# A change to a kernel

A Trainium2 kernel in raw Bass for eight cores. Each change is traced through the code before it is run; then its result is given, and at the end why.

## The inputs

From the reference program:

~~~python
kernel_name = 'mk_dlrm_tower_d1_rec_r8_aa4b4a'
~~~

The reference program's inputs, by name, type and shape, before any split over the cores:

~~~text
dense_ctx: float32 [1024, 16]
ids: int32 [1024, 32]
tbl_0: float32 [12500, 32]
tbl_1: float32 [1000, 32]
tbl_2: float32 [125000, 32]
tbl_3: float32 [1250, 32]
tbl_4: float32 [125000, 32]
tbl_5: float32 [1250, 32]
tbl_6: float32 [1000, 32]
tbl_7: float32 [1250, 32]
tbl_8: float32 [1000, 32]
tbl_9: float32 [125000, 32]
tbl_10: float32 [125000, 32]
tbl_11: float32 [125000, 32]
tbl_12: float32 [1000, 32]
tbl_13: float32 [12500, 32]
tbl_14: float32 [1250, 32]
tbl_15: float32 [12500, 32]
tbl_16: float32 [125000, 32]
tbl_17: float32 [12500, 32]
tbl_18: float32 [12500, 32]
tbl_19: float32 [12500, 32]
tbl_20: float32 [12500, 32]
tbl_21: float32 [1000, 32]
tbl_22: float32 [12500, 32]
tbl_23: float32 [1000, 32]
tbl_24: float32 [12500, 32]
tbl_25: float32 [1250, 32]
tbl_26: float32 [12500, 32]
tbl_27: float32 [1000, 32]
tbl_28: float32 [1250, 32]
tbl_29: float32 [1250, 32]
tbl_30: float32 [1250, 32]
tbl_31: float32 [1250, 32]
W_top1: float32 [272, 512]
b_top1: float32 [512]
W_top2: float32 [512, 256]
b_top2: float32 [256]
W_top3: float32 [256, 1]
L0_rec_filter_0: float32 [1, 1024, 128]
L0_rec_filter_1: float32 [1, 4096, 128]
~~~

## The kernel

This version passes the check below.

~~~python
from contextlib import ExitStack
import numpy as np
import concourse.bass as bass
from concourse import mybir
P = 128
F32 = mybir.dt.float32
F32R = mybir.dt.float32r
I32 = mybir.dt.int32
U32 = mybir.dt.uint32
ALU = mybir.AluOpType
ACT = mybir.ActivationFunctionType
AX = mybir.AxisListType.X
CORES = 8
BATCH = 1024
FIELDS = 32
DIM = 32
UNITS = 128
DENSE = 16
HID1, HID2 = 512, 256
ROWS = BATCH // CORES
GATHER_ROWS = P // FIELDS
GATHERS = ROWS // GATHER_ROWS
SLABS = 8
SLAB_ROWS = ROWS // SLABS
SLAB_GATHERS = SLAB_ROWS // GATHER_ROWS
COLS = SLAB_ROWS * DIM
TILES = COLS // P
TILE_DIM = DIM // TILES
SHIFTS = P // FIELDS
EARLY = 2
FULL = FIELDS // 2 // SHIFTS
LAST = FULL
LAST_FIELDS = FIELDS // 2
CHUNKS = FULL + 1
PAIR_COLS = FULL * P + LAST_FIELDS
BLOCKS = 3
BLOCK_K = BLOCKS * FIELDS
TWO = 2
FOLDS = FULL + TWO
GROUP = 4
TILE_STEPS = FIELDS // GROUP
STEPS = TILES * TILE_STEPS
MIX_BANKS = 6
ROLES = ["ADADADAD", "ADADAADA"] * 2
FIRST_ROLES = ["ADADADAD"] * 3 + ["ADADAADA"]
LAST_ROLES = ["ADADADAD", "ADADADAD", "ADADADDD", "ADADADAD"]
LAST_ADDS = 1
PROD_TILES = 4
MAX_A = max(r.count("A") for r in FIRST_ROLES + ROLES + LAST_ROLES)
EARLY_GATHERS = 5 * SLAB_GATHERS
ALL_TILES = SLABS * TILES
LAST_TILE = ALL_TILES - 1
def roles(tile):
    of_slab = FIRST_ROLES if tile < TILES else ROLES if tile < ALL_TILES - TILES else LAST_ROLES
    return of_slab[tile % TILES]
def a_steps(tile):
    return [k for k, r in enumerate(roles(tile)) if r == "A"]
def d_steps(tile):
    return [k for k, r in enumerate(roles(tile)) if r == "D"]
def prods_before(tile):
    return sum(len(a_steps(i)) for i in range(tile))
def macs_before(tile):
    return sum(len(d_steps(i)) for i in range(tile)) * GROUP
def sums_before(tile):
    return sum(len(a_steps(i)) - 1 for i in range(tile))
LEAD = {
    "x0": [29],
    "pairs": [50, 46, 42, 38, 34], "last high": [31], "last low": [29],
    "layer 1": [26, 23, 20, 17, 15], "finish": [12], "low": [11], "sum": [-7],
}
EARLY_LEAD = {
    1: LEAD | {"x0": [32], "multiply": [32, 31, 30, 29, 28], "copy": [30, 28, 26, 24, 22],
               "transpose": [28, 26, 24, 22, 20], "layer 1": [17, 16, 15, 14, 13], "finish": [9], "low": [8],
               "sum": [-17], "pairs": [], "last high": [], "last low": []},
}
LATER_LEAD = LEAD | {"multiply": [], "copy": [], "transpose": []}
FIRST_SUM_AT = 9
SUM2_AT, FIRST_SUM2_AT = 26, 10
ADD_AT, ADD_LAG = 3, 3
WARM_UP = 36
HALVES = 2
HALF_COLS = COLS // HALVES
HALF_TILES = TILES // HALVES
HALF_ROWS = SLAB_ROWS // HALVES
HALF_GATHERS = SLAB_GATHERS // HALVES
HALF_DIM = DIM // HALF_TILES
GROUPS = HALVES + SLABS - 1
VECTOR_COPIES = [1, 3]
W1_HIGH = [3, 5, 6]
W1_LOW = [2, 4, 5]
W0_LAST_AT = 3
W0_HIGH_AT, W0_LOW_AT = 8, 17
MLP_EARLY = [2, 1, 1]
W1_FIRST, W1_EARLY = 1, 4
def offsets_of_tables(rows):
    first = np.cumsum([0] + rows[:-1])
    return np.tile(first, GATHER_ROWS).astype(np.int32)[:, None]
def fold_rows():
    a, b = np.full((2, P, FOLDS), -1)
    for t in range(FOLDS):
        if t < FULL:
            m, s = np.divmod(np.arange(P), SHIFTS)
            other = (m + s + SHIFTS * t) % FIELDS
            used = np.full(P, True)
        else:
            block, which, m = np.unravel_index(np.arange(P), (P // FIELDS, TWO, LAST_FIELDS))
            other = m + LAST_FIELDS
            used = (block < BLOCKS) & (which == t - FULL)
        a[used, t] = (other * FIELDS + m)[used]
        mirrored = used & (other != m)
        b[mirrored, t] = (m * FIELDS + other)[mirrored]
    return a, b
def block_ones():
    column = np.arange(P)[:, None]
    return np.concatenate([column // TILE_DIM == np.arange(SLAB_ROWS), column // HALF_DIM == np.arange(HALF_ROWS)],
                          axis=1).astype(np.float32)
def column_rows():
    order = np.arange(ROWS).reshape(SLABS, SLAB_GATHERS, GATHER_ROWS)
    first = order[0].reshape(HALVES, HALF_GATHERS, GATHER_ROWS).transpose(0, 2, 1)
    return np.concatenate([first.reshape(-1), order[1:].transpose(0, 2, 1).reshape(-1)])
def group_of(tile):
    return tile // HALF_TILES if tile < TILES else HALVES - 1 + tile // TILES
def copied_by(n, half, t):
    if n > 0:
        return "scalar", HALVES * (CHUNKS - len(VECTOR_COPIES)) + (n - 1) * CHUNKS + t + 1
    mine = [c for c in range(CHUNKS) if (c in VECTOR_COPIES) == (t in VECTOR_COPIES)]
    return "vector" if t in VECTOR_COPIES else "scalar", half * len(mine) + mine.index(t) + 1
def turned_before(n):
    return 0 if n <= 0 else (HALVES + n - 1) * CHUNKS
def wait(engine, semaphore, count):
    if count > 0:
        engine.wait_ge(semaphore, count)
def due(step, work):
    for n in range(1, SLABS):
        for part, lead in enumerate(EARLY_LEAD.get(n, LATER_LEAD)[work]):
            if n * STEPS - lead == step and (work != "pairs" or part < chunks(n)):
                if not work.startswith("last") or has_last(n):
                    yield n, part
def has_last(n):
    return n >= EARLY and (n - EARLY) % TWO == 0
def chunks(n):
    return CHUNKS if has_last(n) else FULL
def pairs_before(n):
    return sum(chunks(m) for m in range(EARLY, n))
def lasts_before(n):
    return sum(has_last(m) for m in range(EARLY, n))
def cur1_before(n):
    return 0 if n <= 0 else HALVES + n - 1
def bank_taken(step):
    tile, k = divmod(step, TILE_STEPS)
    if k in a_steps(tile):
        return "A", prods_before(tile) + a_steps(tile).index(k) + 1
    return "D", macs_before(tile) + (d_steps(tile).index(k) + 1) * GROUP
def build_program(nc, dense_t, ids_t, table, fold_a_in, fold_b_in, w1_in, ones_in,
                  top1_in, top1_d_in, bias1_in, top2_in, bias2_in, top3_in, out):
    ctx = ExitStack()
    with ctx:
        def sb(name, shape, dt=F32):
            return ctx.enter_context(nc.sbuf_tensor(name, shape, dt))
        def ps(name):
            return ctx.enter_context(nc.psum_tensor(name, [P, 512], F32))
        def sem(name):
            return ctx.enter_context(nc.semaphore(name))
        ids_sb = sb("ids_sb", [P, GATHERS + 1], I32)
        idx = sb("idx", [P, GATHERS], I32)
        land = sb("land", [P, GATHERS, DIM])
        x0 = sb("x0", [P, SLABS - EARLY, TILES, FIELDS])
        x0_twice = sb("x0_twice", [P, EARLY, TILES, 2 * FIELDS])
        turning = sb("turning", [P, TILES, PAIR_COLS])
        ident = sb("ident", [P, P])
        base = sb("base", [P, 2, COLS])
        window = sb("window", [P, 2, FULL, COLS])
        base_last = sb("base_last", [BLOCK_K, 2, COLS])
        window_last = sb("window_last", [BLOCK_K, 2, COLS])
        pairs = sb("pairs", [P, 2, CHUNKS, COLS])
        pairs_last = sb("pairs_last", [BLOCK_K, COLS], F32R)
        fold_a = sb("fold_a", [P, FOLDS, UNITS])
        fold_b = sb("fold_b", [P, FOLDS, UNITS])
        tail_a = sb("tail_a", [LAST_FIELDS, UNITS])
        tail_b = sb("tail_b", [LAST_FIELDS, UNITS])
        w0 = sb("w0", [P, FOLDS, UNITS])
        w0_tail = sb("w0_tail", [LAST_FIELDS, UNITS])
        w0_last = sb("w0_last", [BLOCK_K, TWO, UNITS], F32R)
        cur1 = sb("cur1", [P, COLS])
        cur1_hi = sb("cur1_hi", [P, 2, COLS], F32R)
        cur1_lo = sb("cur1_lo", [P, 2, COLS], F32R)
        w1_hi = sb("w1_hi", [P, FIELDS * UNITS], F32R)
        w1_lo = sb("w1_lo", [P, FIELDS * UNITS], F32R)
        prod = sb("prod", [P, PROD_TILES, MAX_A, GROUP * UNITS])
        w1_raw = prod[:, 2:4, :, :].rearrange("p t a c -> p (t a c)")
        part = sb("part", [P, 2, GROUP * UNITS])
        folded = sb("folded", [P, 2 * UNITS])
        cur2 = sb("cur2", [P, 2, UNITS])
        acc2 = sb("acc2", [P, 2, UNITS])
        ones = sb("ones", [P, SLAB_ROWS + HALF_ROWS])
        sum1 = sb("sum1", [P, ROWS])
        sum2 = sb("sum2", [P, ROWS])
        dense = sb("dense", [DENSE, ROWS])
        top1 = sb("top1", [P, 2, HID1])
        top1_d = sb("top1_d", [DENSE, HID1])
        top2 = sb("top2", [P, HID1 // P, HID2])
        top3 = sb("top3", [P, HID2 // P])
        bias1 = sb("bias1", [P, HID1 // P])
        bias2 = sb("bias2", [P, HID2 // P])
        h1 = sb("h1", [P, HID1 // P, ROWS])
        h2 = sb("h2", [P, HID2 // P, ROWS])
        y_sb = sb("y_sb", [1, ROWS])
        mix = [ps(f"mix{i}") for i in range(MIX_BANKS)]
        layer1_ps = ps("layer1_ps")
        sums_ps = ps("sums_ps")
        acc2_ps = sums_ps[:, ROWS:ROWS + UNITS]
        scratch = nc.dram_tensor("fields_scratch", (SLABS, 2 * FIELDS, COLS), F32, kind="Internal").ap()
        ids_loaded = sem("ids_loaded")
        idx_ready = sem("idx_ready")
        gathered_half = [sem(f"gathered_half{i}") for i in range(HALVES)]
        gathered = [None] + [sem(f"gathered{n}") for n in range(1, SLABS)]
        scratch_written = [sem(f"scratch_written{n}") for n in range(SLABS)]
        window_loaded = [sem(f"window_loaded{n}") for n in range(SLABS)]
        last_loaded = [sem(f"last_loaded{n}") for n in range(SLABS)]
        w1_loaded = [sem(f"w1_loaded{k}") for k in range(TILE_STEPS)]
        fold_loaded = sem("fold_loaded")
        last_fold_loaded = sem("last_fold_loaded")
        ones_loaded = sem("ones_loaded")
        mlp_loaded = sem("mlp_loaded")
        ident_steps = sem("ident_steps")
        w0_ready = sem("w0_ready")
        w0_high = sem("w0_high")
        w0_low = sem("w0_low")
        w1_high = sem("w1_high")
        w1_low = sem("w1_low")
        x0_twice_ready = sem("x0_twice_ready")
        x0_ready = sem("x0_ready")
        multiplied = sem("multiplied")
        transposed = sem("transposed")
        copied_scalar = sem("copied_scalar")
        copied_vector = sem("copied_vector")
        pairs_ready = sem("pairs_ready")
        last_high = sem("last_high")
        last_low = sem("last_low")
        layer1_done = sem("layer1_done")
        cur1_ready = sem("cur1_ready")
        lo_ready = sem("lo_ready")
        sum1_ready = sem("sum1_ready")
        mix_done = sem("mix_done")
        prods_done = sem("prods_done")
        macs_done = sem("macs_done")
        sums_done = sem("sums_done")
        folds_done = sem("folds_done")
        last_folded = sem("last_folded")
        last_summed = sem("last_summed")
        acc2_added = sem("acc2_added")
        sum2_done = sem("sum2_done")
        sum2_ready = sem("sum2_ready")
        mlp_done = sem("mlp_done")
        h1_scalar = sem("h1_scalar")
        h1_vector = sem("h1_vector")
        h2_scalar = sem("h2_scalar")
        h2_vector = sem("h2_vector")
        y_ready = sem("y_ready")
        stored = sem("stored")
        block = ctx.enter_context(nc.Block())
        STEP_COLS = GROUP * UNITS
        row, slab = COLS, 2 * FIELDS * COLS
        N_MLP = 7
        def by_tile(ap):
            return ap.rearrange("p (j b d) -> p b j d", b=SLAB_ROWS, d=TILE_DIM)
        def by_row(ap):
            return ap.rearrange("p (b j d) -> p b j d", j=TILES, d=TILE_DIM)
        def mlp_bank(c):
            return mix[(SLABS * STEPS + c) % MIX_BANKS]
        def half_cols(half):
            return slice(half * HALF_COLS, (half + 1) * HALF_COLS)
        def half_by_tile(ap):
            return ap.rearrange("p (j b d) -> p b j d", b=HALF_ROWS, d=HALF_DIM)
        def half_by_row(ap):
            return ap.rearrange("p (b j d) -> p b j d", b=HALF_ROWS, d=HALF_DIM)
        def half_bank(half):
            return (layer1_ps if half == 0 else sums_ps)[:, 0:HALF_COLS]
        def landing(half, t):
            return mix[(half * CHUNKS + t) % MIX_BANKS][:, 0:HALF_COLS]
        def tiles_of(n, half):
            return slice(half * HALF_TILES, (half + 1) * HALF_TILES) if n == 0 else slice(0, TILES)
        def scale_of(n, j, h):
            return x0_twice[:, n, j, h:h + 1] if n < EARLY else x0[:, n - EARLY, j, h:h + 1]
        def x0_pairs(n, half, t):
            tiles = tiles_of(n, half)
            count = tiles.stop - tiles.start
            first = (n * TILES + tiles.start) * 2 * FIELDS
            row_of = [EARLY * TILES * 2 * FIELDS, P]
            by_tiles = [2 * FIELDS, count]
            if t < FULL:
                one = bass.AP(x0_twice, first, [row_of, by_tiles, [1, FIELDS], [0, SHIFTS]])
                other = bass.AP(x0_twice, first + SHIFTS * t, [row_of, by_tiles, [1, FIELDS], [1, SHIFTS]])
                to = turning[:, tiles, t * P:(t + 1) * P].rearrange("p j (m s) -> p j m s", s=SHIFTS)
            else:
                one = bass.AP(x0_twice, first, [row_of, by_tiles, [1, LAST_FIELDS]])
                other = bass.AP(x0_twice, first + LAST_FIELDS, [row_of, by_tiles, [1, LAST_FIELDS]])
                to = turning[:, tiles, FULL * P:]
            return to, one, other
        @block.sync
        def _(sp):
            sp.dma_start(ids_sb[:], ids_t).then_inc(ids_loaded, 16)
            sp.dma_start(fold_a[:, 0:FULL, :], fold_a_in[:, 0:FULL, :]).then_inc(fold_loaded, 16)
            sp.dma_start(tail_a[:], fold_a_in[0:LAST_FIELDS, FULL, :]).then_inc(fold_loaded, 16)
            def read_w1(k):
                cols = slice(k * STEP_COLS, (k + 1) * STEP_COLS)
                sp.dma_start(w1_raw[:, cols], w1_in[k, :, :]).then_inc(w1_loaded[k], 16)
            def write_fields(n):
                sp.wait_ge(gathered[n], 16 * SLAB_GATHERS)
                for copy in range(2):
                    rows = scratch[n, copy * FIELDS:(copy + 1) * FIELDS, :]
                    sp.dma_start(rows.rearrange("f (r g d) -> r f g d", r=GATHER_ROWS, d=DIM),
                                 land[:, n * SLAB_GATHERS:(n + 1) * SLAB_GATHERS, :]
                                 ).then_inc(scratch_written[n], 16)
            def fields(n, first, *dims):
                return bass.AP(scratch.tensor, n * slab + first * row, [*dims, [1, COLS]])
            def read_windows(n):
                sp.wait_ge(scratch_written[n], 16 * 2)
                wait(sp, pairs_ready, pairs_before(n - 1))
                sp.dma_start(base[:, n % 2, :],
                             fields(n, 0, [row, FIELDS], [0, SHIFTS])).then_inc(window_loaded[n], 16)
                for t in range(FULL):
                    sp.dma_start(window[:, n % 2, t, :],
                                 fields(n, SHIFTS * t, [row, FIELDS], [row, SHIFTS])).then_inc(window_loaded[n], 16)
            def read_last(n):
                two = [0 if n + 1 == SLABS else slab, TWO]
                if n + 1 < SLABS:
                    sp.wait_ge(scratch_written[n + 1], 16 * 2)
                for to, first in ((base_last, 0), (window_last, LAST_FIELDS)):
                    for block in range(BLOCKS):
                        sp.dma_start(to[block * FIELDS:(block + 1) * FIELDS, n // TWO % 2, :],
                                     fields(n, first, two, [row, LAST_FIELDS])).then_inc(last_loaded[n], 16)
            for k in range(W1_FIRST, W1_EARLY):
                read_w1(k)
            sp.wait_ge(gathered_half[0], 16 * HALF_GATHERS)
            for k in range(W1_EARLY, TILE_STEPS):
                read_w1(k)
            sp.dma_start(fold_a[:, FULL:, :], fold_a_in[:, FULL:, :]).then_inc(last_fold_loaded, 16)
            sp.dma_start(fold_b[:, FULL:, :], fold_b_in[:, FULL:, :]).then_inc(last_fold_loaded, 16)
            sp.dma_start(ones[:], ones_in).then_inc(ones_loaded, 16)
            for n in range(EARLY, SLABS):
                if has_last(n):
                    write_fields(n)
                read_windows(n)
                if has_last(n):
                    if n + 1 < SLABS:
                        write_fields(n + 1)
                    read_last(n)
                if n == EARLY:
                    sp.dma_start(dense[:], dense_t).then_inc(mlp_loaded, 16)
                    sp.dma_start(top1[:], top1_in).then_inc(mlp_loaded, 16)
                    sp.dma_start(top1_d[:], top1_d_in).then_inc(mlp_loaded, 16)
                    sp.dma_start(top2[:], top2_in).then_inc(mlp_loaded, 16)
                    sp.dma_start(top3[:], top3_in).then_inc(mlp_loaded, 16)
                    sp.dma_start(bias1[:], bias1_in).then_inc(mlp_loaded, 16)
                    sp.dma_start(bias2[:], bias2_in).then_inc(mlp_loaded, 16)
            sp.wait_ge(y_ready, 1)
            sp.dma_start(out, y_sb[:]).then_inc(stored, 16)
            sp.wait_ge(stored, 16)
        @block.gpsimd
        def _(pool):
            def gather(g):
                nc.gpsimd.indirect_dma_start(
                    out=land[:, g, :], out_offset=None, in_=table,
                    in_offset=bass.IndirectOffsetOnAxis(ap=idx[:, g:g + 1].bitcast(U32), axis=0),
                ).then_inc(gathered_half[g // HALF_GATHERS] if g < SLAB_GATHERS else gathered[g // SLAB_GATHERS], 16)
            def add_product(tile, i):
                products = len(a_steps(tile))
                mine = [prod[:, tile % PROD_TILES, a, :] for a in range(products)]
                total = part[:, tile % 2, :]
                if i == 0:
                    wait(pool, folds_done, 2 * (tile - 2) + 1)
                else:
                    pool.wait_ge(sums_done, sums_before(tile) + i)
                if i + 2 < products:
                    pool.wait_ge(prods_done, prods_before(tile) + i + 3)
                    nc.gpsimd.tensor_tensor(total, mine[1] if i == 0 else total, mine[i + 2],
                                            ALU.add).then_inc(sums_done, 1)
                else:
                    pool.wait_ge(macs_done, macs_before(tile + 1))
                    nc.gpsimd.tensor_tensor(total, total, mine[0], ALU.add).then_inc(sums_done, 1)
            def fold(tile, i):
                if i == 0:
                    wait(pool, folds_done, 2 * tile)
                    pool.wait_ge(sums_done, sums_before(tile + 1))
                    nc.gpsimd.tensor_tensor(folded[:], part[:, tile % 2, 0:2 * UNITS], part[:, tile % 2, 2 * UNITS:],
                                            ALU.add).then_inc(folds_done, 1)
                else:
                    pool.wait_ge(folds_done, 2 * tile + 1)
                    wait(pool, acc2_added, tile - 1)
                    nc.gpsimd.tensor_tensor(cur2[:, tile % 2, :], folded[:, 0:UNITS], folded[:, UNITS:],
                                            ALU.add).then_inc(folds_done, 1)
            def add_up(tile):
                additions = len(a_steps(tile)) - 1
                for i in range(additions):
                    add_product(tile, i)
                    if tile > 0 and i < 2:
                        fold(tile - 1, i)
            def add_up_last():
                for i in range(2):
                    fold(LAST_TILE - 1, i)
                for i in range(LAST_ADDS):
                    add_product(LAST_TILE, i)
            nc.gpsimd.memset(ident[:], 0.0).then_inc(ident_steps, 1)
            pool.wait_ge(ident_steps, 1)
            nc.gpsimd.affine_select(out=ident[:], in_=ident[:], compare_op=ALU.not_equal, fill=1.0,
                                    base=0, pattern=[[-1, P]], channel_multiplier=1).then_inc(ident_steps, 1)
            pool.wait_ge(ids_loaded, 16)
            nc.gpsimd.tensor_tensor(idx[:], ids_sb[:, 0:GATHERS],
                                    ids_sb[:, GATHERS:GATHERS + 1].to_broadcast([P, GATHERS]),
                                    ALU.add).then_inc(idx_ready, 1)
            pool.wait_ge(idx_ready, 1)
            for g in range(EARLY_GATHERS):
                gather(g)
            for tile in range(LAST_TILE):
                add_up(tile)
                if EARLY_GATHERS + tile < GATHERS:
                    gather(EARLY_GATHERS + tile)
            add_up_last()
        @block.scalar
        def _(act):
            act.dma_start(fold_b[:, 0:FULL, :], fold_b_in[:, 0:FULL, :]).then_inc(fold_loaded, 16)
            act.dma_start(tail_b[:], fold_b_in[0:LAST_FIELDS, FULL, :]).then_inc(fold_loaded, 16)
            for k in range(W1_FIRST):
                cols = slice(k * STEP_COLS, (k + 1) * STEP_COLS)
                act.dma_start(w1_raw[:, cols], w1_in[k, :, :]).then_inc(w1_loaded[k], 16)
            def round_w1(k):
                cols = slice(k * STEP_COLS, (k + 1) * STEP_COLS)
                act.wait_ge(w1_loaded[k], 16)
                nc.scalar.activation(w1_hi[:, cols], w1_raw[:, cols], ACT.Copy).then_inc(w1_high, 1)
            def round_w0():
                act.wait_ge(w0_ready, 3)
                nc.scalar.activation(w0_last[:], w0[0:BLOCK_K, FULL:, :], ACT.Copy).then_inc(w0_high, 1)
            def multiply(n, s):
                j, k = divmod(s, TILE_STEPS)
                tile = n * TILES + j
                i = a_steps(tile).index(k)
                if s == a_steps(tile)[0] and n >= EARLY:
                    act.wait_ge(x0_ready, n - EARLY + 1)
                if i == 0:
                    before = tile - PROD_TILES
                    wait(act, sums_done, sums_before(before + 1))
                act.wait_ge(mix_done, n * STEPS + s + 1)
                for u in range(GROUP):
                    cols = slice(u * UNITS, (u + 1) * UNITS)
                    h = k * GROUP + u
                    op = nc.scalar.activation(prod[:, tile % PROD_TILES, i, cols],
                                              mix[(n * STEPS + s) % MIX_BANKS][:, cols],
                                              ACT.Copy, scale=scale_of(n, j, h))
                op.then_inc(prods_done, 1)
            def round_last(n):
                act.wait_ge(pairs_ready, pairs_before(n) + CHUNKS)
                wait(act, layer1_done, cur1_before(n) if n > EARLY else 0)
                nc.scalar.activation(pairs_last[:], pairs[0:BLOCK_K, n % 2, LAST, :], ACT.Copy).then_inc(last_high, 1)
            def copy_pairs(n, half, t):
                act.wait_ge(transposed, turned_before(n) + half * CHUNKS + t + 1)
                k = P if t < FULL else LAST_FIELDS
                cols, came = (half_cols(half), landing(half, t)) if n == 0 else (slice(0, COLS), layer1_ps[:])
                nc.scalar.activation(pairs[0:k, n, t, cols], came[0:k, :], ACT.Copy).then_inc(copied_scalar, 1)
            def finish_first(half):
                came = half_bank(half)
                act.wait_ge(layer1_done, half + 1)
                nc.scalar.activation(cur1_hi[:, 0, half_cols(half)], came, ACT.Relu)
                nc.scalar.activation(half_by_row(cur1[:, half_cols(half)]), half_by_tile(came),
                                     ACT.Relu).then_inc(cur1_ready, 1)
            def finish_layer1(n):
                act.wait_ge(layer1_done, cur1_before(n) + 1)
                wait(act, mix_done, (n - 1) * STEPS)
                nc.scalar.activation(cur1_hi[:, n % 2, :], layer1_ps[:], ACT.Relu)
                act.wait_ge(sum1_ready, n)
                nc.scalar.activation(by_row(cur1[:]), by_tile(layer1_ps[:]), ACT.Relu).then_inc(cur1_ready, 1)
            rounded = 0
            for half in range(HALVES):
                for k in range(rounded, W1_HIGH[half]):
                    round_w1(k)
                rounded = W1_HIGH[half]
                if half > 0:
                    finish_first(half - 1)
                for t in range(CHUNKS):
                    if t not in VECTOR_COPIES:
                        copy_pairs(0, half, t)
            for k in range(rounded, W1_HIGH[HALVES]):
                round_w1(k)
            finish_first(HALVES - 1)
            for k in range(W1_HIGH[HALVES], TILE_STEPS):
                round_w1(k)
            for n in range(SLABS):
                for s in range(STEPS):
                    if s % TILE_STEPS in a_steps(n * TILES + s // TILE_STEPS):
                        multiply(n, s)
                    if n * STEPS + s == W0_HIGH_AT:
                        round_w0()
                    for later, t in due(n * STEPS + s, "copy"):
                        copy_pairs(later, 0, t)
                    for later, _ in due(n * STEPS + s, "last high"):
                        round_last(later)
                    for later, _ in due(n * STEPS + s, "finish"):
                        finish_layer1(later)
            act.wait_ge(sum2_done, GROUPS)
            nc.scalar.activation(sum2[:], sums_ps[:, 0:ROWS], ACT.Copy).then_inc(sum2_ready, 1)
            act.wait_ge(mlp_loaded, 16 * N_MLP)
            for c in range(0, HID1 // P, 2):
                act.wait_ge(mlp_done, c + 1)
                nc.scalar.activation(h1[:, c, :], mlp_bank(c)[:, 0:ROWS], ACT.Relu,
                                     bias=bias1[:, c:c + 1]).then_inc(h1_scalar, 1)
            act.wait_ge(mlp_done, HID1 // P + 1)
            nc.scalar.activation(h2[:, 0, :], mlp_bank(HID1 // P)[:, 0:ROWS], ACT.Relu,
                                 bias=bias2[:, 0:1]).then_inc(h2_scalar, 1)
            act.wait_ge(mlp_done, HID1 // P + HID2 // P + 1)
            nc.scalar.activation(y_sb[:], layer1_ps[0:1, 0:ROWS], ACT.Copy).then_inc(y_ready, 1)
        @block.vector
        def _(dve):
            def low_w1(k):
                cols = slice(k * STEP_COLS, (k + 1) * STEP_COLS)
                dve.wait_ge(w1_high, k + 1)
                nc.vector.tensor_tensor(w1_lo[:, cols], w1_raw[:, cols], w1_hi[:, cols].bitcast(F32),
                                        ALU.subtract).then_inc(w1_low, 1)
            def low_w0():
                dve.wait_ge(w0_high, 1)
                low = slice(2 * FIELDS, 3 * FIELDS)
                nc.vector.tensor_tensor(w0_last[low, :, :], w0[low, FULL:, :], w0_last[low, :, :].bitcast(F32),
                                        ALU.subtract).then_inc(w0_low, 1)
            def transpose_twice(n, half):
                if n == 0:
                    dve.wait_ge(gathered_half[half], 16 * HALF_GATHERS)
                else:
                    dve.wait_ge(gathered[n], 16 * SLAB_GATHERS)
                tiles = tiles_of(n, half)
                mine = land[:, n * SLAB_GATHERS + tiles.start:n * SLAB_GATHERS + tiles.stop, :]
                mine = mine.rearrange("p g (j d) -> p j g d", j=tiles.stop - tiles.start)
                for copy in range(2):
                    nc.vector.transpose(x0_twice[:, n, tiles, copy * FIELDS:(copy + 1) * FIELDS],
                                        mine).then_inc(x0_twice_ready, 1)
            def transpose_x0(n):
                if n < EARLY:
                    transpose_twice(n, 0)
                    return
                dve.wait_ge(gathered[n], 16 * SLAB_GATHERS)
                mine = land[:, n * SLAB_GATHERS:(n + 1) * SLAB_GATHERS, :]
                nc.vector.transpose(x0[:, n - EARLY, :, :],
                                    mine.rearrange("p g (j d) -> p j g d", j=TILES)).then_inc(x0_ready, 1)
            def multiply_columns(n, half, t):
                if t == 0:
                    dve.wait_ge(x0_twice_ready, 2 * (half + 1 if n == 0 else cur1_before(n) + 1))
                    wait(dve, transposed, turned_before(n))
                to, one, other = x0_pairs(n, half, t)
                nc.vector.tensor_tensor(to, one, other, ALU.mult).then_inc(multiplied, 1)
            def copy_first_pairs(half, t):
                dve.wait_ge(transposed, half * CHUNKS + t + 1)
                nc.vector.tensor_copy(pairs[:, 0, t, half_cols(half)], landing(half, t)).then_inc(copied_vector, 1)
            def multiply_pairs(n, i):
                if i == 0:
                    dve.wait_ge(window_loaded[n], 16 * (FULL + 1))
                    dve.wait_ge(layer1_done, cur1_before(n - 1))
                if i < FULL:
                    nc.vector.tensor_tensor(by_tile(pairs[:, n % 2, i, :]), by_row(window[:, n % 2, i, :]),
                                            by_row(base[:, n % 2, :]), ALU.mult).then_inc(pairs_ready, 1)
                else:
                    dve.wait_ge(last_loaded[n], 16 * 2 * BLOCKS)
                    two = n // TWO % 2
                    wait(dve, last_low, lasts_before(n))
                    nc.vector.tensor_tensor(by_tile(pairs[0:BLOCK_K, n % 2, LAST, :]), by_row(window_last[:, two, :]),
                                            by_row(base_last[:, two, :]), ALU.mult).then_inc(pairs_ready, 1)
            def split_last(n):
                dve.wait_ge(last_high, lasts_before(n) + 1)
                low = slice(FIELDS, 2 * FIELDS)
                nc.vector.tensor_tensor(pairs_last[low, :], pairs[low, n % 2, LAST, :],
                                        pairs_last[low, :].bitcast(F32), ALU.subtract).then_inc(last_low, 1)
            def split_first(half):
                cols = half_cols(half)
                dve.wait_ge(cur1_ready, half + 1)
                nc.vector.scalar_tensor_tensor(cur1_lo[:, 0, cols], half_bank(half), 0.0,
                                               cur1_hi[:, 0, cols].bitcast(F32),
                                               ALU.max, ALU.subtract).then_inc(lo_ready, 1)
            def split_low(n):
                dve.wait_ge(cur1_ready, cur1_before(n + 1))
                wait(dve, mix_done, (n - 1) * STEPS)
                nc.vector.scalar_tensor_tensor(cur1_lo[:, n % 2, :], layer1_ps[:], 0.0,
                                               cur1_hi[:, n % 2, :].bitcast(F32),
                                               ALU.max, ALU.subtract).then_inc(lo_ready, 1)
            def sum_layer1(n):
                dve.wait_ge(cur1_ready, cur1_before(n + 1))
                nc.vector.tensor_reduce(sum1[:, n * SLAB_ROWS:(n + 1) * SLAB_ROWS],
                                        cur1[:].rearrange("p (b d) -> p b d", d=DIM), AX,
                                        ALU.add).then_inc(sum1_ready, 1)
            def multiply_add(n, s):
                j, k = divmod(s, TILE_STEPS)
                tile = n * TILES + j
                i = d_steps(tile).index(k)
                if s == d_steps(tile)[0] and n >= EARLY:
                    dve.wait_ge(x0_ready, n - EARLY + 1)
                if i == 0:
                    dve.wait_ge(prods_done, prods_before(tile) + 1)
                dve.wait_ge(mix_done, n * STEPS + s + 1)
                for u in range(GROUP):
                    cols = slice(u * UNITS, (u + 1) * UNITS)
                    h = k * GROUP + u
                    so_far = prod[:, tile % PROD_TILES, 0, cols]
                    if i > 0:
                        dve.wait_ge(macs_done, macs_before(tile) + (i - 1) * GROUP + u + 1)
                    nc.vector.scalar_tensor_tensor(so_far, mix[(n * STEPS + s) % MIX_BANKS][:, cols],
                                                   scale_of(n, j, h), so_far,
                                                   ALU.mult, ALU.add).then_inc(macs_done, 1)
            def add_tile(tile):
                group = group_of(tile)
                first = tile == 0 or group_of(tile - 1) < group
                last = tile == LAST_TILE or group_of(tile + 1) > group
                so_far = acc2_ps
                to = acc2[:, group % 2, :] if last or tile == LAST_TILE - 1 else acc2_ps
                if tile == LAST_TILE:
                    dve.wait_ge(last_summed, 1)
                    cur2_tile = layer1_ps[:, 0:UNITS]
                    so_far = to
                else:
                    dve.wait_ge(folds_done, 2 * (tile + 1))
                    cur2_tile = cur2[:, tile % 2, :]
                if first:
                    wait(dve, sum2_done, group)
                    nc.vector.tensor_scalar(to, cur2_tile, 0.0, None, ALU.max).then_inc(acc2_added, 1)
                else:
                    dve.wait_ge(acc2_added, tile)
                    nc.vector.scalar_tensor_tensor(to, cur2_tile, 0.0, so_far, ALU.max, ALU.add).then_inc(acc2_added, 1)
            def fold_last():
                added = part[:, LAST_TILE % 2, :]
                dve.wait_ge(sums_done, sums_before(LAST_TILE) + LAST_ADDS)
                dve.wait_ge(folds_done, 2 * LAST_TILE)
                nc.vector.tensor_tensor(folded[:], added[:, 0:2 * UNITS], added[:, 2 * UNITS:],
                                        ALU.add).then_inc(last_folded, 1)
                dve.wait_ge(last_folded, 1)
                nc.vector.tensor_tensor(cur2[:, LAST_TILE % 2, :], folded[:, 0:UNITS], folded[:, UNITS:],
                                        ALU.add).then_inc(last_folded, 1)
            def fold_filter(parts):
                nc.vector.tensor_tensor(w0[:, parts, :], fold_a[:, parts, :], fold_b[:, parts, :],
                                        ALU.add).then_inc(w0_ready, 1)
            dve.wait_ge(fold_loaded, 16 * 4)
            fold_filter(slice(0, FULL))
            nc.vector.tensor_tensor(w0_tail[:], tail_a[:], tail_b[:], ALU.add).then_inc(w0_ready, 1)
            lowered = 0
            for half in range(HALVES):
                for k in range(lowered, W1_LOW[half]):
                    low_w1(k)
                lowered = W1_LOW[half]
                transpose_twice(0, half)
                for t in range(CHUNKS):
                    multiply_columns(0, half, t)
                if half > 0:
                    split_first(half - 1)
                for t in VECTOR_COPIES:
                    copy_first_pairs(half, t)
            for k in range(lowered, W1_LOW[HALVES]):
                low_w1(k)
            split_first(HALVES - 1)
            for k in range(W1_LOW[HALVES], TILE_STEPS):
                low_w1(k)
            for n in range(SLABS):
                for s in range(STEPS):
                    j, k = divmod(s, TILE_STEPS)
                    tile = n * TILES + j
                    if k in d_steps(tile):
                        multiply_add(n, s)
                    if k == ADD_AT and tile >= ADD_LAG:
                        add_tile(tile - ADD_LAG)
                    for later, _ in due(n * STEPS + s, "x0"):
                        transpose_x0(later)
                    if n * STEPS + s == W0_LAST_AT:
                        dve.wait_ge(last_fold_loaded, 32)
                        fold_filter(slice(FULL, FOLDS))
                    if n * STEPS + s == W0_LOW_AT:
                        low_w0()
                    if n * STEPS + s == FIRST_SUM_AT:
                        sum_layer1(0)
                    for later, t in due(n * STEPS + s, "multiply"):
                        multiply_columns(later, 0, t)
                    for later, i in due(n * STEPS + s, "pairs"):
                        multiply_pairs(later, i)
                    for later, _ in due(n * STEPS + s, "last low"):
                        split_last(later)
                    for later, _ in due(n * STEPS + s, "low"):
                        split_low(later)
                    for later, _ in due(n * STEPS + s, "sum"):
                        sum_layer1(later)
            for tile in range(ALL_TILES - ADD_LAG, LAST_TILE - 1):
                add_tile(tile)
            fold_last()
            add_tile(LAST_TILE - 1)
            add_tile(LAST_TILE)
            for c in range(1, HID1 // P, 2):
                dve.wait_ge(mlp_done, c + 1)
                nc.vector.tensor_scalar(h1[:, c, :], mlp_bank(c)[:, 0:ROWS], bias1[:, c:c + 1], 0.0,
                                        ALU.add, ALU.max).then_inc(h1_vector, 1)
            dve.wait_ge(mlp_done, HID1 // P + 2)
            nc.vector.tensor_scalar(h2[:, 1, :], mlp_bank(HID1 // P + 1)[:, 0:ROWS], bias2[:, 1:2], 0.0,
                                    ALU.add, ALU.max).then_inc(h2_vector, 1)
        @block.tensor
        def _(pe):
            def wait_copied(n, half, t):
                who, count = copied_by(n, half, t)
                pe.wait_ge(copied_vector if who == "vector" else copied_scalar, count)
            def transpose_columns(n, half, t):
                pe.wait_ge(multiplied, turned_before(n) + half * CHUNKS + t + 1)
                if n > 0 and t == 0:
                    pe.wait_ge(lo_ready, cur1_before(n))
                elif n > 0:
                    wait_copied(n, half, t - 1)
                elif half * CHUNKS + t >= MIX_BANKS:
                    wait_copied(0, 0, half * CHUNKS + t - MIX_BANKS)
                tiles = tiles_of(n, half)
                came = landing(half, t) if n == 0 else layer1_ps[:]
                k = P if t < FULL else LAST_FIELDS
                for i in range(tiles.stop - tiles.start):
                    op = nc.tensor.transpose(came[0:k, i * P:(i + 1) * P],
                                             turning[:, tiles.start + i, t * P:t * P + k], ident[:])
                op.then_inc(transposed, 1)
            def filter0(t):
                return w0[:, t, :] if t < FULL else w0_tail[:]
            def first_layer1(half, t):
                wait_copied(0, half, t)
                k = P if t < FULL else LAST_FIELDS
                op = nc.tensor.matmul(half_bank(half), filter0(t), pairs[0:k, 0, t, half_cols(half)],
                                      start=(t == 0), stop=(t == LAST))
                if t == LAST:
                    op.then_inc(layer1_done, 1)
            def layer1(n, t):
                if n < EARLY:
                    if t == 0:
                        wait_copied(n, 0, LAST)
                    k = P if t < FULL else LAST_FIELDS
                    op = nc.tensor.matmul(layer1_ps[:], filter0(t), pairs[0:k, n, t, :], start=(t == 0), stop=(t == LAST))
                    if t == LAST:
                        op.then_inc(layer1_done, 1)
                    return
                if t == 0:
                    pe.wait_ge(lo_ready, cur1_before(n))
                if t < FULL:
                    pe.wait_ge(pairs_ready, pairs_before(n) + t + 1)
                    nc.tensor.matmul(layer1_ps[:], filter0(t), pairs[:, n % 2, t, :], start=(t == 0), stop=False)
                else:
                    pe.wait_ge(last_low, lasts_before(n + 1))
                    nc.tensor.matmul(layer1_ps[:], w0_last[:, (n - EARLY) % TWO, :], pairs_last[:],
                                     start=False, stop=True).then_inc(layer1_done, 1)
            def layer2(n, s):
                j, k = divmod(s, TILE_STEPS)
                step = n * STEPS + s
                if n == 0 and k == 0 and j % HALF_TILES == 0:
                    pe.wait_ge(lo_ready, j // HALF_TILES + 1)
                elif s == 0:
                    pe.wait_ge(lo_ready, cur1_before(n + 1))
                if n == 0 and j == 0:
                    pe.wait_ge(w1_low, k + 1)
                if step >= MIX_BANKS:
                    who, count = bank_taken(step - MIX_BANKS)
                    pe.wait_ge(prods_done if who == "A" else macs_done, count)
                bank = mix[step % MIX_BANKS]
                hi, lo = cur1_hi[:, n % 2, j * P:(j + 1) * P], cur1_lo[:, n % 2, j * P:(j + 1) * P]
                cols = slice(k * STEP_COLS, (k + 1) * STEP_COLS)
                nc.tensor.matmul(bank[:], hi, w1_hi[:, cols], start=True, stop=False)
                nc.tensor.matmul(bank[:], hi, w1_lo[:, cols], start=False, stop=False)
                nc.tensor.matmul(bank[:], lo, w1_hi[:, cols], start=False, stop=True).then_inc(mix_done, 1)
            def sum_layer2(group):
                if group < HALVES:
                    tiles, rows, first, count = (group + 1) * HALF_TILES, ones[:, SLAB_ROWS:], group * HALF_ROWS, HALF_ROWS
                else:
                    slab = group - HALVES + 1
                    tiles, rows, first, count = (slab + 1) * TILES, ones[:, 0:SLAB_ROWS], slab * SLAB_ROWS, SLAB_ROWS
                pe.wait_ge(acc2_added, tiles)
                nc.tensor.matmul(sums_ps[:, first:first + count], acc2[:, group % 2, :], rows,
                                 start=True, stop=True).then_inc(sum2_done, 1)
            pe.wait_ge(ident_steps, 2)
            for _ in range(WARM_UP):
                nc.tensor.transpose(sums_ps[:, 0:P], ident[:], ident[:])
            for half in range(HALVES):
                for t in range(CHUNKS):
                    transpose_columns(0, half, t)
                if half == 0:
                    pe.wait_ge(w0_ready, 2)
                for t in range(CHUNKS):
                    first_layer1(half, t)
            for n in range(SLABS):
                for s in range(STEPS):
                    for later, t in due(n * STEPS + s, "transpose"):
                        transpose_columns(later, 0, t)
                    for later, t in due(n * STEPS + s, "layer 1"):
                        if later == EARLY and t == 0:
                            pe.wait_ge(w0_low, 1)
                        layer1(later, t)
                    if n == 1 and s == FIRST_SUM2_AT:
                        pe.wait_ge(ones_loaded, 16)
                        sum_layer2(0)
                    if n > 0 and s == SUM2_AT:
                        sum_layer2(HALVES - 2 + n)
                    layer2(n, s)
            def mlp1(c, part, weights, moving):
                return nc.tensor.matmul(mlp_bank(c)[:, 0:ROWS], weights, moving, start=(part == 0), stop=(part == 2))
            def begin_mlp1(chunks):
                for c in chunks:
                    who, count = bank_taken(SLABS * STEPS - MIX_BANKS + c)
                    pe.wait_ge(prods_done if who == "A" else macs_done, count)
                    mlp1(c, 0, top1[:, 0, hidden1[c]], sum1[:])
                    mlp1(c, 1, top1_d[:, hidden1[c]], dense[:])
            def sum_last_tile():
                products, total = len(a_steps(LAST_TILE)), layer1_ps[:, 0:UNITS]
                slots = [*range(LAST_ADDS + 2, products), 0]
                for i in slots:
                    if i > 0:
                        pe.wait_ge(prods_done, prods_before(LAST_TILE) + i + 1)
                    for u in range(GROUP):
                        if i == 0:
                            pe.wait_ge(macs_done, macs_before(ALL_TILES) - GROUP + u + 1)
                        nc.tensor.matmul(total, ident[:], prod[:, LAST_TILE % PROD_TILES, i, u * UNITS:(u + 1) * UNITS],
                                         start=(i == slots[0] and u == 0), stop=False)
                pe.wait_ge(last_folded, 2)
                nc.tensor.matmul(total, ident[:], cur2[:, LAST_TILE % 2, :],
                                 start=False, stop=True).then_inc(last_summed, 1)
            hidden1 = [slice(c * P, (c + 1) * P) for c in range(HID1 // P)]
            pe.wait_ge(mlp_loaded, 16 * N_MLP)
            pe.wait_ge(sum1_ready, SLABS)
            pe.wait_ge(lo_ready, cur1_before(SLABS))
            begun = np.cumsum([0] + MLP_EARLY)
            begin_mlp1(range(begun[0], begun[1]))
            sum_last_tile()
            begin_mlp1(range(begun[1], begun[2]))
            sum_layer2(GROUPS - 1)
            begin_mlp1(range(begun[2], begun[3]))
            pe.wait_ge(sum2_ready, 1)
            for c, units in enumerate(hidden1):
                mlp1(c, 2, top1[:, 1, units], sum2[:]).then_inc(mlp_done, 1)
            pe.wait_ge(prods_done, prods_before(ALL_TILES))
            pe.wait_ge(macs_done, macs_before(ALL_TILES))
            for i in range(HID1 // P):
                pe.wait_ge(h1_scalar if i % 2 == 0 else h1_vector, i // 2 + 1)
                for c in range(HID2 // P):
                    op = nc.tensor.matmul(mlp_bank(HID1 // P + c)[:, 0:ROWS], top2[:, i, c * P:(c + 1) * P], h1[:, i, :],
                                          start=(i == 0), stop=(i == HID1 // P - 1))
                    if i == HID1 // P - 1:
                        op.then_inc(mlp_done, 1)
            for i in range(HID2 // P):
                pe.wait_ge(h2_scalar if i == 0 else h2_vector, 1)
                op = nc.tensor.matmul(layer1_ps[0:1, 0:ROWS], top3[:, i:i + 1], h2[:, i, :],
                                      start=(i == 0), stop=(i == HID2 // P - 1))
            op.then_inc(mlp_done, 1)
def kernel(**inputs):
    import concourse.bacc as bacc
    from concourse.bass_utils import run_bass_kernel_spmd
    tables = [np.asarray(inputs[f"tbl_{f}"]) for f in range(FIELDS)]
    ids = np.asarray(inputs["ids"]).reshape(CORES, GATHERS, GATHER_ROWS, FIELDS)
    ids = ids.transpose(0, 2, 3, 1).reshape(CORES, P, GATHERS)
    offsets = np.broadcast_to(offsets_of_tables([len(t) for t in tables]), (CORES, P, 1))
    ids = np.concatenate([ids, offsets], axis=2)
    order = column_rows()
    dense = np.asarray(inputs["dense_ctx"]).reshape(CORES, ROWS, DENSE)[:, order].transpose(0, 2, 1)
    filter0 = np.asarray(inputs["L0_rec_filter_0"])[0]
    filter0 = np.concatenate([filter0, np.zeros((1, UNITS), filter0.dtype)])
    fold_a, fold_b = fold_rows()
    filter1 = np.asarray(inputs["L0_rec_filter_1"]).reshape(FIELDS, UNITS, UNITS)
    top1 = np.asarray(inputs["W_top1"])
    shared = {
        "table": np.concatenate(tables),
        "fold_a": filter0[fold_a],
        "fold_b": filter0[fold_b],
        "w1": filter1.transpose(1, 0, 2).reshape(UNITS, TILE_STEPS, GROUP * UNITS).transpose(1, 0, 2),
        "ones": block_ones(),
        "top1": top1[:2 * P].reshape(2, P, HID1).transpose(1, 0, 2),
        "top1_dense": top1[2 * P:],
        "bias1": np.asarray(inputs["b_top1"]).reshape(HID1 // P, P).T,
        "top2": np.asarray(inputs["W_top2"]).reshape(HID1 // P, P, HID2).transpose(1, 0, 2),
        "bias2": np.asarray(inputs["b_top2"]).reshape(HID2 // P, P).T,
        "top3": np.asarray(inputs["W_top3"]).reshape(HID2 // P, P).T,
    }
    shared = {name: np.ascontiguousarray(a) for name, a in shared.items()}
    split = {"dense_t": np.ascontiguousarray(dense), "ids_t": np.ascontiguousarray(ids)}
    nc = bacc.Bacc("TRN2", target_bir_lowering=False)
    ap = {}
    for name, a in shared.items():
        ap[name] = nc.dram_tensor(f"in_{name}", a.shape, mybir.dt.from_np(a.dtype), kind="ExternalInput").ap()
    for name, a in split.items():
        ap[name] = nc.dram_tensor(f"in_{name}", a.shape[1:], mybir.dt.from_np(a.dtype), kind="ExternalInput").ap()
    out = nc.dram_tensor("out_y", (1, ROWS), F32, kind="ExternalOutput").ap()
    build_program(nc, ap["dense_t"], ap["ids_t"], ap["table"], ap["fold_a"], ap["fold_b"],
                  ap["w1"], ap["ones"], ap["top1"], ap["top1_dense"], ap["bias1"], ap["top2"], ap["bias2"],
                  ap["top3"], out)
    shared = {f"in_{name}": a for name, a in shared.items()}
    maps = [dict(shared, **{f"in_{name}": a[core] for name, a in split.items()}) for core in range(CORES)]
    result = run_bass_kernel_spmd(nc, maps, core_ids=list(range(CORES)))
    back = np.argsort(order)
    return np.concatenate([result.results[core]["out_y"].reshape(ROWS, 1)[back] for core in range(CORES)])
~~~

## The check

Each version is built for the chip and then run in the instruction-level simulator with its race detector on. The run must end, and the outputs must be finite and agree with the reference within bounds. A version can fail by a data race, a semaphore race, a deadlock, NaN or inf, wrong values, a read of memory that it has not written, or a refusal by the build. The simulator fills memory that was never written with NaN and refuses most reads of bytes that still belong to an earlier tile. The race detector takes semaphore waits and drains, with what follows from them, as order. Queue order serves between TensorE's matmuls and transposes, except in the row-tile case below; on another engine it does not order a compute instruction's write after an earlier compute instruction's read, whatever the distance. It also counts as data races, when nothing orders them, two engines on one PSUM bank and 32-partition quadrant, reads included; two matmuls from different row tiles of one tiling mode into one bank and quadrant; and two Pool instructions in which different Q7 cores both read or both write the same 16 partitions, the cores being counted from each operand's start partition. A wait on an engine's compute instruction covers its earlier compute instructions. Most reads of SBUF or PSUM bytes last written under another tensor's name are refused, padding included.

## Change 1, to the kernel above

~~~diff
--- before.py
+++ after.py
@@ -50,6 +50,8 @@
 EARLY_GATHERS = 5 * SLAB_GATHERS
 ALL_TILES = SLABS * TILES
 LAST_TILE = ALL_TILES - 1
+BY_DMA = ALL_TILES - 2
+HALF_SLOTS = 2
 def roles(tile):
     of_slab = FIRST_ROLES if tile < TILES else ROLES if tile < ALL_TILES - TILES else LAST_ROLES
     return of_slab[tile % TILES]
@@ -61,8 +63,11 @@
     return sum(len(a_steps(i)) for i in range(tile))
 def macs_before(tile):
     return sum(len(d_steps(i)) for i in range(tile)) * GROUP
+def additions(tile):
+    products = len(a_steps(tile))
+    return products - HALF_SLOTS - 1 if tile < BY_DMA else products - 1
 def sums_before(tile):
-    return sum(len(a_steps(i)) - 1 for i in range(tile))
+    return sum(additions(i) for i in range(tile))
 LEAD = {
     "x0": [29],
     "pairs": [50, 46, 42, 38, 34], "last high": [31], "last low": [29],
@@ -244,6 +249,7 @@
         mix_done = sem("mix_done")
         prods_done = sem("prods_done")
         macs_done = sem("macs_done")
+        slots_added = [sem(f"slots_added{i}") for i in range(2)]
         sums_done = sem("sums_done")
         folds_done = sem("folds_done")
         last_folded = sem("last_folded")
@@ -390,15 +396,31 @@
                     wait(pool, acc2_added, tile - 1)
                     nc.gpsimd.tensor_tensor(cur2[:, tile % 2, :], folded[:, 0:UNITS], folded[:, UNITS:],
                                             ALU.add).then_inc(folds_done, 1)
-            def add_up(tile):
-                additions = len(a_steps(tile)) - 1
-                for i in range(additions):
-                    add_product(tile, i)
-                    if tile > 0 and i < 2:
-                        fold(tile - 1, i)
+            def add_slots(tile):
+                slots = prod[:, tile % PROD_TILES, 0:2 * HALF_SLOTS, :].rearrange("p a c -> p (a c)")
+                half = HALF_SLOTS * GROUP * UNITS
+                pool.wait_ge(prods_done, prods_before(tile) + 2 * HALF_SLOTS)
+                pool.wait_ge(macs_done, macs_before(tile + 1))
+                nc.gpsimd.dma_start(slots[:, 0:half], slots[:, half:], accum_op=ALU.add
+                                    ).then_inc(slots_added[tile % 2], 16)
+            def add_rest(tile):
+                mine = [prod[:, tile % PROD_TILES, a, :] for a in range(len(a_steps(tile)))]
+                total = part[:, tile % 2, :]
+                pool.wait_ge(slots_added[tile % 2], 16 * (tile // 2 + 1))
+                wait(pool, folds_done, 2 * (tile - 2) + 1)
+                nc.gpsimd.tensor_tensor(total, mine[0], mine[1], ALU.add).then_inc(sums_done, 1)
+                for i, more in enumerate(mine[2 * HALF_SLOTS:]):
+                    pool.wait_ge(prods_done, prods_before(tile) + 2 * HALF_SLOTS + i + 1)
+                    pool.wait_ge(sums_done, sums_before(tile) + i + 1)
+                    nc.gpsimd.tensor_tensor(total, total, more, ALU.add).then_inc(sums_done, 1)
+                for i in range(2):
+                    fold(tile, i)
             def add_up_last():
+                add_rest(BY_DMA - 1)
+                for i in range(additions(BY_DMA)):
+                    add_product(BY_DMA, i)
                 for i in range(2):
-                    fold(LAST_TILE - 1, i)
+                    fold(BY_DMA, i)
                 for i in range(LAST_ADDS):
                     add_product(LAST_TILE, i)
             nc.gpsimd.memset(ident[:], 0.0).then_inc(ident_steps, 1)
@@ -412,8 +434,10 @@
             pool.wait_ge(idx_ready, 1)
             for g in range(EARLY_GATHERS):
                 gather(g)
-            for tile in range(LAST_TILE):
-                add_up(tile)
+            for tile in range(BY_DMA):
+                add_slots(tile)
+                if tile > 0:
+                    add_rest(tile - 1)
                 if EARLY_GATHERS + tile < GATHERS:
                     gather(EARLY_GATHERS + tile)
             add_up_last()
~~~

### Trace

1. The diff in order.
 - Constants: `BY_DMA = 30`, `HALF_SLOTS = 2`.
 - `additions(tile)` feeds `sums_before`, so every `sums_done` count is rescaled.
 - Two new semaphores, `slots_added[0..1]`.
 - `add_up` is replaced by `add_slots` (an accumulating DMA inside `prod`, waiting on `prods_done` and `macs_done`) and `add_rest` (Pool adds into `part`, then both folds).
 - `add_up_last` now covers rest(29), tile 30 by `add_product`, its folds, and one add of tile 31.
 - The main loop runs tiles 0..29: slots(tile), rest(tile-1), gather.

2. Counts. "ADADADAD" has 4 products, "ADADAADA" has 5, tile 30 "ADADADDD" has 3, and tile 31 has 4. `additions` gives 4 → 1, 5 → 2, tile 30 → 2, tile 31 → 3. `add_rest` makes one `sums_done` increment for `mine[0] + mine[1]` and one per element of `mine[4:]`: 1 for four products, 2 for five. Tile 30 makes two through `range(additions(BY_DMA))`. Tile 31 makes `LAST_ADDS` = 1, and `fold_last` waits `sums_before(31) + 1`. The counts agree with the increments.

3. Arithmetic. The slice `prod[:, tile % 4, 0:4, :]` is [128, 4, 512], contiguous per partition, so the rearrange gives [128, 2048] and `half` = 1024. The DMA makes slot0 += slot2 and slot1 += slot3. Then `total` = slot0 + slot1, plus slot 4 when present. That is every product once, with the multiply-adds in slot 0. No tile below 30 has fewer than 4 A steps, so slots 2 and 3 are always written by this tile.

4. Legality. The DMA is issued from GpSimd, fp32 to fp32, SBUF to SBUF, with 128 partitions as dim 0 and 4096-byte rows. The Trainium skill's DMA page gives per-element accumulate to the GpSimd queue only, which is the queue used. Source and destination columns are disjoint and none is named twice. Elements per row are 1024. SBUF does not grow. The semaphore lists total under 100.

5. Are the DMA's inputs finished? `prods_done >= prods_before(tile) + 4` covers ACT's writes to slots 0..3, because ACT increments once per slot after its four activations and a wait covers earlier instructions. `macs_done >= macs_before(tile + 1)` covers DVE's last write to slot 0. For tile 0: prods 4, macs 16. For a five-product tile, ACT may still be writing slot 4; the DMA stops at slot 3, so those bytes are disjoint.

6. Does anything else touch the destination while the accumulate runs? The same page warns that an accumulate beside another access of its bytes loses data. The next writer of the ring slot is ACT for tile+4, which at i == 0 has `wait(act, sums_done, sums_before(before + 1))`. That last sum follows, on Pool, `pool.wait_ge(slots_added[tile % 2], 16 * (tile // 2 + 1))`. So DMA → Pool add → ACT is chained, for the source slots too. DVE enters the slot behind `prods_done` of the new tile, which follows ACT's wait. Slot 4's read is covered by the same final sum.

7. Can `slots_added` be met by the wrong DMA? Sequence: slots(0); slots(1), rest(0) waits sem0 >= 16; slots(2) on sem0; rest(1) waits sem1 >= 16; slots(3); rest(2) waits sem0 >= 32. Each next DMA on a semaphore is issued after the wait for the previous full count, so a partial count cannot be borrowed. Middle: tile 14, sem0 >= 128. Last: rest(29) waits sem1 >= 240, the 15th odd tile. The bound is exact.

8. Pool to Pool order through `part`, `folded` and `cur2`.
 - `part[tile % 2]`: first write after `folds_done >= 2 * (tile - 2) + 1`, the fold that read it.
 - The second add waits `sums_before(tile) + i + 1`, with i = 0 meaning the first add is done; it also waits for prod 5.
 - `fold(tile, 0)` waits `sums_before(tile + 1)` and `folds_done >= 2 * tile`, so `folded` is free.
 - `fold(tile, 1)` waits `2 * tile + 1` and `acc2_added >= tile - 1`, so DVE has read `cur2` of tile-2.
 The old interleaving of folds between adds is gone, but no wait depended on it.

9. Tile 30: `add_product(30, 0)` waits folds 57 and prods +3, and adds slots 1 and 2. i = 1 waits one sum and all macs, and adds slot 0. Then fold(30). Tile 31: i = 0 waits folds 59 and prods +3. PE reads slots 3 and 0 of tile 31 as before; no DMA touches tile 31, and its ring slot 3 was last used by tile 27, whose sums gate ACT.

10. Could the later folds deadlock? Fold(T) now comes after add_slots(T+1), which needs all macs of T+1. DVE asks for fold(T) at tile T+3, step 3, after finishing T+1's macs. ACT at tile T+4 needs sums(T), likewise after its T+1 prods. `fold(T, 1)` needs acc2 of tile T-2, which DVE adds in tile T+1 at k = 3; DVE gets there by fold(T-2), already issued in the previous iteration. First case: DVE at tile 3 needs fold(0), issued after slots(1). Last: fold(30, 1) needs `acc2_added` 29, so tile 28 added during tile 31; fold(28) is issued in iteration 29, so this closes.

11. PE's blocking sums: at step 42, `sum_layer2(0)` waits `acc2_added` 2. DVE adds tile 1 at step 35, needing fold(1), which needs macs of tile 2 (steps to 23). At n, s = 26 the wait is 4n; DVE adds tile 4n-1 at local step 19, needing fold(4n-1) and thus macs of tile 4n, local steps to 7. PE has issued those. No cycle appears.

12. Gathers 20..31 are issued in iterations 0..11, each after rest(tile-1). Slab 5 is gathered by iteration 3, before its DVE use at step 131; slab 7 by iteration 11 (steps near 95), before step 195. SP's `write_fields(7)` feeds pairs(6) from step 142, also later.

13. `w1_raw` overlays ring slots 2 and 3. The DMA for tile 2 follows tile 2's prods, which follow `mix_done`, which follows PE's `w1_low` waits from tile 0. The raw reads are long finished.

14. Weighing: no fault is found. The riskiest new access is the in-place accumulate into slots 0 and 1 while ACT and DVE recycle `prod`; it is closed by the `slots_added` wait ahead of the sums that ACT waits for. What is left is the builder's treatment of an SBUF-to-SBUF accumulate, which the printed lines do not show, and a changed fp32 summation order, which is small. The forecast is a pass.

Verdict before the run: it passes the check (chance of passing: 86 in 100).

### Result

The version passed the check. It also gave the right result on a Trainium2 chip.

## Why change 1 passed

A near version failed with a data race:

~~~text
RaceCondition: Single-core race (core 0)
READ(part) without proper synchronization with prior op WRITE(part) which is Pool instruction #172, but this READ is only synchronized with Pool instructions through #171.
Prior Instruction I-651 :  PL TensorTensor wait:S[folds_done]>=55 out=[dt.float32@part_set+512:[[1024, 128], [1, 512]]] in=[dt.float32@prod_set+2560:[[10240, 128], [1, 512]], dt.float32@prod_set+3072:[[10240, 128], [1, 512]]] op=AluOpType.add  update:S[sums_done]++1
[cut]
~~~

From that version to this one:

~~~diff
--- before.py
+++ after.py
@@ -417,11 +417,9 @@
                     fold(tile, i)
             def add_up_last():
-                before = BY_DMA
-                add_product(before, 0)
-                add_rest(before - 1)
-                for i in range(1, additions(before)):
-                    add_product(before, i)
+                add_rest(BY_DMA - 1)
+                for i in range(additions(BY_DMA)):
+                    add_product(BY_DMA, i)
                 for i in range(2):
-                    fold(before, i)
+                    fold(BY_DMA, i)
                 for i in range(LAST_ADDS):
                     add_product(LAST_TILE, i)
~~~

The fragile point is `sums_done`: one counter shared by all tiles, so a wait names a position in Pool's order of issue. `sums_before(29)` is 5 + 36 + 1 = 42 and `additions(29)` is 1, so `fold(29, 0)` waits `sums_done` >= `sums_before(30)` = 43. In this version `add_rest(BY_DMA - 1)` stands first in `add_up_last`, so its only addition makes increment 43, and `part[:, 1, :]` is written before the fold reads it.

The near version issued `add_product(before, 0)` for tile 30 first. That took increment 43, and tile 29's addition became 44, so the fold's wait for 43 covered only the instruction before the real producer. The message fits: the unordered write is #172 with `folds_done` >= 55 = 2 * 27 + 1, output `part_set+512` (odd tile), and inputs at `prod_set+2560` and `+3072` (ring slot 1, products 0 and 1), which is tile 29. The read is covered only through #171. The message's reader is cut; it is likely `fold(29, 0)`. The rule, from the message, is that a semaphore wait covers Pool instructions only up to the one whose increment meets it.

The accumulating DMA is ordered by `pool.wait_ge(slots_added[tile % 2], 16 * (tile // 2 + 1))`, with one DMA in flight per semaphore.

The trace in hindsight. The forecast was right. Steps 2, 6, 7 and 8 decided it: the counts agree, the DMA is chained to the next writer, and the folds wait for `sums_before(tile + 1)`. Step 8 did not say that this count also needs tile 29's addition issued before any of tile 30's.

Step 10 is false in "already issued in the previous iteration": fold(T) is issued in iteration T+1 and fold(T-2) in iteration T-1, two earlier. Step 12 is false in "feeds pairs(6) from step 142": slab 7's rows enter pairs(6) only through `read_last(6)`, first used by the last chunk at 192 - 34 = step 158. Neither alters the conclusion.

The pass, with a right result on the chip, settles step 14's doubt about the SBUF-to-SBUF accumulate and the summation order.

To carry over. When several tiles count on one semaphore through a prefix sum such as `sums_before`, check after any reordering of the issue that each wait's number is still reached by its own producer and not by another tile's instruction; equal totals do not show this.
